# A change to a kernel

A Trainium2 kernel in Tile. Each change is traced through the code before it is run; then its result is given, and at the end why.

## The inputs

The reference program's inputs, by name, type and shape:

~~~text
L0_attn_hidden_states: float32 [16, 512, 256]
L0_attn_W_in: float32 [256, 1024]
L0_attn_conv_w: float32 [4, 512]
L0_attn_conv_b: float32 [512]
L0_attn_W_x: float32 [512, 48]
L0_attn_W_dt: float32 [16, 512]
L0_attn_b_dt: float32 [512]
L0_attn_A_log: float32 [512, 16]
L0_attn_D: float32 [512]
L0_attn_W_out: float32 [512, 256]
L0_ffn_w_gate: float32 [704, 256]
L0_ffn_w_up: float32 [704, 256]
L0_ffn_w_down: float32 [256, 704]
L1_attn_Wq: float32 [256, 256]
L1_attn_bq: float32 [256]
L1_attn_Wk: float32 [256, 256]
L1_attn_bk: float32 [256]
L1_attn_Wv: float32 [256, 256]
L1_attn_bv: float32 [256]
L1_attn_Wo: float32 [256, 256]
L1_attn_bo: float32 [256]
L1_ffn_base_w: float32 [256, 256]
L1_ffn_base_b: float32 [256]
L1_ffn_lora_A: float32 [256, 8]
L1_ffn_lora_B: float32 [8, 8, 256]
L1_ffn_router_w: float32 [8, 256]
L1_ffn_router_b: float32 [8]
~~~

## The kernel

This version passes the check below. Parts that the changes do not touch are left out, as marked.

~~~python
from contextlib import ExitStack
import concourse.bass as bass
import concourse.tile as tile
from concourse import mybir
from concourse._compat import with_exitstack
from concourse.masks import make_identity
F32 = mybir.dt.float32
BF16 = mybir.dt.bfloat16
AF = mybir.ActivationFunctionType
ALU = mybir.AluOpType
AX = mybir.AxisListType
PSUM = bass.MemoryType.PSUM
P = 128
NB, SEQ, D = 16, 512, 256
NC4 = SEQ // P
KD = D // P
DFF = 704
KF = 6
BLK = 16
DI = 512
NDC = DI // P
NS = 16
DTR = 16
DCONV = 4
NH, HD = 16, 16
NE, NR = 8, 8
NX = NE * NR + 1
EPS = 1e-5
MASKED = -1e30
# ... lines 30 to 61 left out
):
    nc = tc.nc
    const = ctx.enter_context(tc.tile_pool(name="const", bufs=1))
    lnp = ctx.enter_context(tc.tile_pool(name="ln", bufs=2))
    ident = const.tile([P, P], F32, name="ident")
    make_identity(nc, ident)
    ones = const.tile([1, P], F32, name="ones")
    nc.gpsimd.memset(ones, 1.0)
    eps = const.tile([P, 1], F32, name="eps")
    nc.gpsimd.memset(eps, EPS)
    xs = []
    for b in range(NB):
        xb = const.tile([P, NC4, D], F32, name=f"x{b}", tag=f"x{b}")
        xs.append(xb)
    def load_x(b):
        nc.sync.dma_start(out=xs[b], in_=hidden[b].rearrange("(c p) d -> p c d", p=P))
    def store_x(b):
        nc.sync.dma_start(out=out[b].rearrange("(c p) d -> p c d", p=P), in_=xs[b])
    def layernorm(b):
        x = xs[b]
        st = lnp.tile([P, NC4, 6], F32, name="st", tag="st")
        mv = lnp.tile([P, NC4, 2], F32, name="mv", tag="mv")
        for c in range(NC4):
            nc.vector.bn_stats(out=st[:, c, :], in_=x[:, c, :])
            nc.vector.bn_aggr(out=mv[:, c, :], in_=st[:, c, :])
        sd = lnp.tile([P, NC4], F32, name="sd", tag="sd")
        nc.scalar.activation(sd, mv[:, :, 1], AF.Sqrt, bias=eps)
        rs = lnp.tile([P, NC4], F32, name="rs", tag="rs")
        nc.vector.reciprocal(rs, sd)
        xh = lnp.tile([P, NC4, D], F32, name="xh", tag="xh")
        for c in range(NC4):
            nc.vector.tensor_scalar(
                xh[:, c, :], x[:, c, :], mv[:, c, 0:1], rs[:, c : c + 1],
                op0=ALU.subtract, op1=ALU.mult,
            )
        return xh
    def transpose_seq(xh, dst, psum_pool, tag):
        for k in range(KD):
            pt = psum_pool.tile([P, SEQ], F32, name="pt", tag=tag)
            for c in range(NC4):
                nc.tensor.transpose(
                    pt[:, c * P : (c + 1) * P], xh[:, c, k * P : (k + 1) * P], ident
                )
            nc.scalar.copy(dst[:, k, :], pt)
    BIG = float(2 ** 22)
    def quantise(pool, src, dst, n):
# ... lines 108 to 110 left out
        ns = pool.tile([P, nb], F32, name="ns", tag="q_ns")
        nc.vector.tensor_reduce(
            ns, s3, axis=AX.X, op=ALU.max, apply_absolute_value=True
        )
        nc.vector.tensor_scalar(ns, ns, -1.0 / 6.0, -1e-12, op0=ALU.mult, op1=ALU.min)
        ri = pool.tile([P, nb], F32, name="ri", tag="q_ri")
        nc.vector.reciprocal(ri, ns)
        nc.vector.tensor_scalar(ri, ri, 2.0 ** -24 - 1.0, None, op0=ALU.mult)
        v = pool.tile([P, n], F32, name="v", tag="q_v")
        v3 = v.rearrange("p (n k) -> p n k", k=BLK)
        nc.vector.tensor_tensor(
            v3, s3, ri.unsqueeze(2).to_broadcast([P, nb, BLK]), op=ALU.mult
        )
        c = pool.tile([P, n], F32, name="c", tag="q_c")
        nc.scalar.activation(c, v, AF.Abs, scale=BIG)
        yield
        nc.vector.scalar_tensor_tensor(v, c, 1.5 * BIG, v, op0=ALU.max, op1=ALU.add)
        nc.vector.scalar_tensor_tensor(v, c, 1.5 * BIG, v, op0=ALU.max, op1=ALU.subtract)
        nc.vector.tensor_tensor(
            d3, v3, ns.unsqueeze(2).to_broadcast([P, nb, BLK]), op=ALU.mult
        )
    def ffn_weights(wpool):
        wgT = wpool.tile([P, KD, DFF], F32, name="wgT")
        wuT = wpool.tile([P, KD, DFF], F32, name="wuT")
        wdT = wpool.tile([P, KF, D], F32, name="wdT")
        with tc.tile_pool(name="wq", bufs=1) as wq, tc.tile_pool(
            name="wq_ps", bufs=2, space=PSUM
        ) as wps:
            nfull = DFF // P
            rest = DFF - nfull * P
            for src, dst in ((w_gate, wgT), (w_up, wuT)):
                raw = wq.tile([P, KF, D], F32, name="raw", tag="raw", bufs=2)
                nc.vector.memset(raw[:, nfull, :], 0.0)
                nc.sync.dma_start(
                    out=raw[:, :nfull, :],
                    in_=src[: nfull * P, :].rearrange("(c p) k -> p c k", p=P),
                )
                nc.sync.dma_start(out=raw[:rest, nfull, :], in_=src[nfull * P :, :])
                q = wq.tile([P, KF, D], F32, name="q", tag="q", bufs=2)
                for _ in quantise(
                    wq, raw.rearrange("p c k -> p (c k)"),
                    q.rearrange("p c k -> p (c k)"), KF * D,
                ):
                    pass
                for k in range(KD):
                    for c0, c1 in ((0, 4), (4, KF)):
                        pt = wps.tile([P, 4, P], F32, name="pt", tag="pt")
                        for c in range(c0, c1):
                            nc.tensor.transpose(
                                pt[:, c - c0, :], q[:, c, k * P : (k + 1) * P], ident
                            )
                        w = min(c1 * P, DFF) - c0 * P
                        nc.scalar.copy(
                            dst[:, k, c0 * P : c0 * P + w],
                            pt.rearrange("p c f -> p (c f)")[:, :w],
                        )
            raw = wq.tile([P, KD, DFF], F32, name="rawd", tag="raw", bufs=2)
            nc.sync.dma_start(out=raw, in_=w_down.rearrange("(c p) k -> p c k", p=P))
            q = wq.tile([P, KD, DFF], F32, name="qd", tag="q", bufs=2)
            for _ in quantise(
                wq, raw.rearrange("p c k -> p (c k)"),
                q.rearrange("p c k -> p (c k)"), KD * DFF,
            ):
                pass
            for f in range(KF):
                fw = min(P, DFF - f * P)
                pt = wps.tile([P, 4, P], F32, name="pt", tag="pt")
                for c in range(KD):
                    nc.tensor.transpose(
                        pt[:fw, c, :], q[:, c, f * P : f * P + fw], ident
                    )
                nc.scalar.copy(
                    wdT[:fw, f, :].rearrange("p (c m) -> p c m", c=KD), pt[:fw, :KD, :]
                )
        return wgT, wuT, wdT
    def ffn_phase(weights, first):
        wgT, wuT, wdT = weights
        HF = DFF // 2
        with tc.tile_pool(name="f", bufs=2) as fp, tc.tile_pool(
            name="f_ps", bufs=2, space=PSUM
        ) as ps:
            xTs, hs, hqs = {}, {}, {}
            def make_x(b):
                xh = layernorm(b)
                xq = fp.tile([P, NC4, D], F32, name="xq", tag="xq")
                yield from quantise(
                    fp, xh.rearrange("p c d -> p (c d)"),
                    xq.rearrange("p c d -> p (c d)"), NC4 * D,
                )
                yield
                xT = fp.tile([P, KD, SEQ], F32, name="xT", tag="xT")
                transpose_seq(xq, xT, ps, "tr")
                xTs[b] = xT
            def make_h(b, pair, j):
                xT, h = xTs[b], hs[b, pair]
                c = pair * 2 + j
                for half in range(2):
                    cols = slice(half * HF, (half + 1) * HF)
                    g = ps.tile([P, HF], F32, name="g", tag="g")
                    u = ps.tile([P, HF], F32, name="u", tag="u")
# ... lines 211 to 216 left out
                    sl = fp.tile([P, HF], F32, name="sl", tag="sl", bufs=3)
                    nc.scalar.activation(sl, g, AF.Silu)
                    nc.vector.tensor_tensor(h[:, j, cols], sl, u, op=ALU.mult)
            def quantise_h(b, pair):
                h = hs.pop((b, pair))
                hq = fp.tile([P, 2, DFF], F32, name="hq", tag="hq")
                hqs[b, pair] = hq
                yield from quantise(
                    fp, h.rearrange("p c f -> p (c f)"),
                    hq.rearrange("p c f -> p (c f)"), 2 * DFF,
                )
            def make_o(b, pair, j):
                hq = hqs[b, pair]
                c = pair * 2 + j
                hT = fp.tile([P, KF, P], F32, name="hT", tag="hT")
                for f0, f1 in ((0, 4), (4, KF)):
                    pt = ps.tile([P, 4, P], F32, name="pt", tag="tr")
# ... lines 234 to 243 left out
                o = ps.tile([P, D], F32, name="o", tag="o")
# ... lines 245 to 259 left out
            units = [(b, pair) for b in range(NB) for pair in range(2)]
            ahead = iter(())
            for n in range(len(units) + 2):
                H = units[n] if n < len(units) else None
                Q = units[n - 1] if 0 <= n - 1 < len(units) else None
                O = units[n - 2] if n >= 2 else None
                if H and H[1] == 0:
                    if first and H[0] + 3 < NB:
                        load_x(H[0] + 3)
                    ahead = make_x(H[0] + 1) if H[0] + 1 < NB else iter(())
                quant = quantise_h(*Q) if Q else iter(())
                if H:
                    hs[H] = fp.tile([P, 2, DFF], F32, name="h", tag="h")
                    make_h(*H, 0)
                next(quant, None)
                if O:
                    make_o(*O, 0)
                next(ahead, None)
                if H:
                    make_h(*H, 1)
                next(quant, None)
                if O:
                    make_o(*O, 1)
                    del hqs[O]
                next(ahead, None)
    def mamba_phase():
        with tc.tile_pool(name="mw", bufs=1) as mw, tc.tile_pool(
            name="m1", bufs=1
        ) as m1, tc.tile_pool(name="m2", bufs=2) as m2, tc.tile_pool(
            name="m_y", bufs=1, space=PSUM
        ) as ps_y, tc.tile_pool(name="m_c", bufs=1, space=PSUM) as ps_c, tc.tile_pool(
            name="m_da", bufs=2, space=PSUM
        ) as ps_da, tc.tile_pool(name="m_ps", bufs=1, space=PSUM) as ps, tc.tile_pool(
            name="m_d", bufs=2, space=bass.MemoryType.DRAM
        ) as md:
            w_in = mw.tile([P, KD, 2 * DI], F32, name="w_in")
            nc.sync.dma_start(out=w_in, in_=W_in.rearrange("(k p) f -> p k f", p=P))
            PW = 80
            w_x = mw.tile([P, NDC, PW], F32, name="w_x")
            nc.vector.memset(w_x, 0.0)
            wx_src = W_x.rearrange("(c p) f -> p c f", p=P)
            for i in range(3):
                nc.sync.dma_start(
                    out=w_x[:, :, 32 * i : 32 * i + 16],
                    in_=wx_src[:, :, 16 * i : 16 * (i + 1)],
                )
            w_dt = mw.tile([DTR, DI], F32, name="w_dt")
            nc.sync.dma_start(out=w_dt, in_=W_dt)
            w_out = mw.tile([P, NDC, D], F32, name="w_out")
            nc.sync.dma_start(out=w_out, in_=W_out.rearrange("(c p) f -> p c f", p=P))
            cw = mw.tile([P, NDC, DCONV], F32, name="cw")
            nc.sync.dma_start(out=cw, in_=conv_wT.rearrange("(c p) k -> p c k", p=P))
            a_neg = mw.tile([P, NDC, NS], F32, name="a_neg")
            nc.sync.dma_start(out=a_neg, in_=A_log.rearrange("(c p) n -> p c n", p=P))
            nc.scalar.activation(a_neg, a_neg, AF.Exp)
            nc.vector.tensor_scalar(a_neg, a_neg, -1.0, None, op0=ALU.mult)
            vecs = {}
            for name, src in (("cb", conv_b), ("bdt", b_dt), ("dsk", D_skip)):
                t = mw.tile([P, NDC], F32, name=name)
                nc.sync.dma_start(out=t, in_=src.rearrange("(c p) -> p c", p=P))
                vecs[name] = t
            dskd = mw.tile([P, NDC, P], F32, name="dskd")
            for c in range(NDC):
                nc.vector.tensor_scalar(
                    dskd[:, c, :], ident, vecs["dsk"][:, c : c + 1], None, op0=ALU.mult
                )
            state, xTs, brows = {}, {}, {}
            def in_proj(xT, f):
                p = ps.tile([P, SEQ], F32, name="p", tag="mm")
                for k in range(KD):
                    nc.tensor.matmul(
                        p, lhsT=w_in[:, k, f * P : (f + 1) * P], rhs=xT[:, k, :],
                        start=(k == 0), stop=(k == KD - 1),
                    )
                return p
            def fetch_b(b, n):
                t = m2.tile([P, SEQ], F32, name="bt", tag="bt", bufs=3)
                nc.sync.dma_start(
                    out=t, in_=state[b][4][n : n + 1, :].to_broadcast([P, SEQ])
                )
                brows[b, n] = t
            def prepare(b):
                xh = layernorm(b)
                yield
                xT = m1.tile([P, KD, SEQ], F32, name="xT", tag="xT", bufs=2)
                transpose_seq(xh, xT, ps, "mm")
                xTs[b] = xT
                yield
                u = m1.tile([P, NDC, SEQ], F32, name="u", tag="u")
                for c in range(NDC):
                    xp = m1.tile([P, SEQ + DCONV - 1], F32, name="xp", tag="xp", bufs=2)
                    nc.gpsimd.memset(xp[:, : DCONV - 1], 0.0)
                    p = in_proj(xT, c)
                    nc.scalar.copy(xp[:, DCONV - 1 :], p)
                    nc.vector.tensor_scalar(
                        u[:, c, :], xp[:, :SEQ], cw[:, c, 0:1], None, op0=ALU.mult
                    )
                    for k in range(1, DCONV):
                        nc.vector.scalar_tensor_tensor(
                            u[:, c, :], xp[:, k : k + SEQ], cw[:, c, k : k + 1], u[:, c, :],
                            op0=ALU.mult, op1=ALU.add,
                        )
                    yield
                for c in range(NDC):
                    nc.scalar.activation(
                        u[:, c, :], u[:, c, :], AF.Silu, bias=vecs["cb"][:, c : c + 1]
                    )
                if b:
                    gate(b - 1)
                yield
                pp = ps.tile([PW, SEQ], F32, name="pp", tag="mm")
                for c in range(NDC):
                    nc.tensor.matmul(
                        pp, lhsT=w_x[:, c, :], rhs=u[:, c, :],
                        start=(c == 0), stop=(c == NDC - 1),
                    )
                proj = m2.tile([PW, SEQ], F32, name="proj", tag="proj")
                nc.scalar.copy(proj, pp)
                bd = md.tile([NS, SEQ], F32, name="bd", tag="bd")
                nc.sync.dma_start(out=bd, in_=proj[32 : 32 + NS, :])
                yield
                dt = m2.tile([P, NDC, SEQ], F32, name="dt", tag="dt")
                dtu = m2.tile([P, NDC, SEQ], F32, name="dtu", tag="dtu")
                for c in range(NDC):
                    p = ps.tile([P, SEQ], F32, name="p", tag="mm")
                    nc.tensor.matmul(
                        p, lhsT=w_dt[:, c * P : (c + 1) * P], rhs=proj[:DTR, :],
                        start=True, stop=True,
                    )
                    bdt = vecs["bdt"][:, c : c + 1]
                    nc.scalar.activation(dt[:, c, :], p, AF.Relu, bias=bdt)
                    e = dtu[:, c, :]
                    nc.scalar.activation(e, p, AF.Abs, bias=bdt)
                    nc.scalar.activation(e, e, AF.Exp, scale=-1.0)
                    if c == 1:
                        yield
                yield
                for c in range(NDC):
                    e = dtu[:, c, :]
                    lg = m1.tile([P, SEQ], F32, name="lg", tag="lg", bufs=2)
                    nc.scalar.activation(lg, e, AF.Ln, bias=1.0)
                    w1 = m1.tile([P, SEQ], F32, name="w1", tag="w1", bufs=2)
                    nc.vector.tensor_scalar(
                        w1, e, 1.0, 1.0, op0=ALU.add, op1=ALU.subtract
                    )
                    nc.vector.scalar_tensor_tensor(
                        lg, w1, 0.0, lg, op0=ALU.is_gt, op1=ALU.mult
                    )
                    nc.gpsimd.tensor_tensor(w1, e, w1, op=ALU.subtract)
                    nc.gpsimd.tensor_tensor(lg, lg, w1, op=ALU.add)
                    nc.gpsimd.tensor_tensor(dt[:, c, :], dt[:, c, :], lg, op=ALU.add)
                    nc.gpsimd.tensor_tensor(e, dt[:, c, :], u[:, c, :], op=ALU.mult)
                    if c == 1:
                        yield
                state[b] = (u, proj, dt, dtu, bd)
            zss = {}
            def gate(b):
                xT = xTs.pop(b)
                zs = m1.tile([P, NDC, SEQ], F32, name="zs", tag="zs")
                for c in range(NDC):
                    p = in_proj(xT, NDC + c)
                    nc.scalar.activation(zs[:, c, :], p, AF.Silu)
                zss[b] = zs
            def finish(b, y):
                zs = zss.pop(b)
                del state[b]
                for half in range(2):
                    cs = slice(2 * half, 2 * half + 2)
                    nc.vector.tensor_tensor(
                        zs[:, cs, :], zs[:, cs, :], y[:, cs, :], op=ALU.mult
                    )
                for t in range(0, NC4, 2):
                    o = ps.tile([P, 2, D], F32, name="o", tag="mm")
                    for j in range(2):
                        for c in range(NDC):
                            nc.tensor.matmul(
                                o[:, j, :], lhsT=zs[:, c, (t + j) * P : (t + j + 1) * P],
                                rhs=w_out[:, c, :], start=(c == 0), stop=(c == NDC - 1),
                            )
                    xc = xs[b][:, t : t + 2, :]
                    nc.vector.tensor_tensor(xc, xc, o, op=ALU.add)
            def c_row(b, n):
                proj = state[b][1]
                p = ps_c.tile([P, SEQ], F32, name="cp", tag="cp")
                nc.tensor.matmul(
                    p, lhsT=ident[64 : 64 + NS, 64 + n : 65 + n].to_broadcast([NS, P]),
                    rhs=proj[64 : 64 + NS, :], start=True, stop=True,
                )
                return p
            for _ in prepare(0):
                pass
            for n in range(2):
                fetch_b(0, n)
            for b in range(NB):
                ahead = prepare(b + 1) if b + 1 < NB else iter(())
                u, _, dt, dtu, _ = state[b]
                y = ps_y.tile([P, NDC, SEQ], F32, name="y", tag="y")
                for c in range(NDC):
                    nc.tensor.matmul(
                        y[:, c, :], lhsT=dskd[:, c, :], rhs=u[:, c, :], start=True, stop=False
                    )
                late = None
                def weigh(h, half, n, cp):
                    nc.vector.tensor_tensor(
                        h, h, cp.unsqueeze(1).to_broadcast([P, 2, SEQ]), op=ALU.mult
                    )
                    for j in range(2):
                        nc.tensor.matmul(
                            y[:, 2 * half + j, :], lhsT=ident, rhs=h[:, j, :],
                            start=False, stop=(n == NS - 1),
                        )
                for n in range(NS):
                    if n + 2 < NS:
                        fetch_b(b, n + 2)
                    bs = brows.pop((b, n))
                    cp = None
                    for half in range(2):
                        cs = slice(2 * half, 2 * half + 2)
                        bx = m2.tile([P, 2, SEQ], F32, name="bx", tag="bx")
                        nc.gpsimd.tensor_tensor(
                            bx, dtu[:, cs, :],
                            bs.unsqueeze(1).to_broadcast([P, 2, SEQ]), op=ALU.mult,
                        )
                        h = m2.tile([P, 2, SEQ], F32, name="h", tag="h", bufs=3)
                        for j in range(2):
                            c = 2 * half + j
                            da = ps_da.tile([P, SEQ], F32, name="da", tag="da")
                            nc.scalar.activation(
                                da, dt[:, c, :], AF.Exp, scale=a_neg[:, c, n : n + 1]
                            )
                            nc.vector.tensor_tensor_scan(
                                h[:, j, :], da, bx[:, j, :], 0.0, op0=ALU.mult, op1=ALU.add
                            )
                        if late:
                            weigh(*late)
                        if half == 0:
                            cp = c_row(b, n)
                        late = (h, half, n, cp)
                    next(ahead, None)
                weigh(*late)
                for _ in ahead:
                    pass
                if b + 1 < NB:
                    for n in range(2):
                        fetch_b(b + 1, n)
                else:
                    gate(b)
                finish(b, y)
    def lora_weights(wpool):
        wb = wpool.tile([P, KD, D], F32, name="lw_base")
        nc.sync.dma_start(out=wb, in_=base_wT.rearrange("(k p) f -> p k f", p=P))
        wr = wpool.tile([P, KD, NE + NR], F32, name="lw_small")
        nc.sync.dma_start(
            out=wr[:, :, :NE], in_=router_wT.rearrange("(k p) f -> p k f", p=P)
        )
        nc.sync.dma_start(
            out=wr[:, :, NE:], in_=lora_A.rearrange("(k p) f -> p k f", p=P)
        )
        lb = wpool.tile([NX, D], F32, name="lw_B")
        nc.sync.dma_start(out=lb[: NE * NR, :], in_=lora_B.rearrange("e r d -> (e r) d"))
        nc.vector.tensor_scalar(
            lb[: NE * NR, :], lb[: NE * NR, :], 2.0, None, op0=ALU.mult
        )
        nc.sync.dma_start(out=lb[NE * NR :, :], in_=base_b.unsqueeze(0))
        br = wpool.tile([1, NE + NR], F32, name="lw_br")
        nc.vector.memset(br, 0.0)
        nc.sync.dma_start(out=br[:, :NE], in_=router_b.unsqueeze(0))
        return wb, wr, lb, br
    def lora_phase(weights, last):
        wb, wr, lb, br = weights
        with tc.tile_pool(name="l", bufs=2) as lp, tc.tile_pool(
            name="l_ps", bufs=2, space=PSUM
        ) as ps:
            def part_g(b):
                xh = layernorm(b)
                xT = lp.tile([P, KD, SEQ], F32, name="xT", tag="xT")
                transpose_seq(xh, xT, ps, "tr")
                sm = ps.tile([P, NC4, NE + NR], F32, name="sm", tag="sm")
                for c in range(NC4):
                    for k in range(KD):
                        nc.tensor.matmul(
                            sm[:, c, :], lhsT=xT[:, k, c * P : (c + 1) * P],
                            rhs=wr[:, k, :], start=(k == 0), stop=False,
                        )
                    nc.tensor.matmul(sm[:, c, :], lhsT=ones, rhs=br, start=False, stop=True)
                s = lp.tile([P, NC4, NE + NR], F32, name="s", tag="s")
                nc.vector.tensor_copy(s, sm)
                lg, mid = s[:, :, :NE], s[:, :, NE:]
                mx = lp.tile([P, NC4], F32, name="mx", tag="mx")
                nc.vector.tensor_reduce(mx, lg, axis=AX.X, op=ALU.max)
                ex = lp.tile([P, NC4, NE], F32, name="ex", tag="ex")
# ... lines 551 to 556 left out
                gt = lp.tile([P, NC4, NE], BF16, name="gt", tag="gt")
# ... lines 558 to 560 left out
                cb = lp.tile([P, NC4, NX], F32, name="cb", tag="cb")
# ... lines 562 to 569 left out
            def part_o(b, xT, cb):
                pt = ps.tile([NX, SEQ], F32, name="pt", tag="ct")
# ... lines 572 to 575 left out
                cT = lp.tile([NX, SEQ], F32, name="cT", tag="cT")
                nc.scalar.copy(cT, pt)
                for c in range(NC4):
                    o = ps.tile([P, D], F32, name="o", tag="o")
# ... lines 580 to 597 left out
    def attn_phase():
        RS, RM = HD, HD + 1
        NJ = NH // 4
        HV = HD + 1
        VW = NH * HV + 16
        EOFF = (0, 512, 896, 1152)
        EW = 1280
        with tc.tile_pool(name="aw", bufs=1) as aw, tc.tile_pool(
            name="a", bufs=2
        ) as ap, tc.tile_pool(name="a_s", bufs=3, space=PSUM) as ps_s, tc.tile_pool(
            name="a_ps", bufs=2, space=PSUM
        ) as ps:
            wqk = []
            for name, w in (("q", Wq), ("k", Wk)):
                t = aw.tile([P, KD, NH, 32], F32, name=f"w{name}")
# ... lines 613 to 620 left out
            for name, w in (("v", Wv), ("o", Wo)):
                t = aw.tile([P, KD, D], F32, name=f"w{name}")
                nc.sync.dma_start(out=t, in_=w.rearrange("(k p) f -> p k f", p=P))
                wvo.append(t)
            bvb = aw.tile([P, D], F32, name="bvb")
            nc.sync.dma_start(out=bvb, in_=bv.unsqueeze(0).to_broadcast([P, D]))
            bob = aw.tile([P, D], F32, name="bob")
            nc.sync.dma_start(out=bob, in_=bo.unsqueeze(0).to_broadcast([P, D]))
            bq_t = aw.tile([P, NJ], F32, name="bq_t")
            nc.vector.memset(bq_t, 0.0)
            bk_t = aw.tile([P, NJ], F32, name="bk_t")
# ... lines 632 to 637 left out
            prow = aw.tile([P, 1], F32, name="prow")
# ... lines 639 to 645 left out
            is_s = aw.tile([P, 1], F32, name="is_s")
            nc.vector.tensor_scalar(is_s, prow, float(RS), None, op0=ALU.is_equal)
            neg_m = aw.tile([P, 1], F32, name="neg_m")
# ... lines 649 to 652 left out
            slope = aw.tile([P, NJ], F32, name="slope")
# ... lines 654 to 660 left out
            pos = aw.tile([P, SEQ], F32, name="pos")
# ... lines 662 to 665 left out
            kadd = aw.tile([P, NJ, SEQ], F32, name="kadd")
# ... lines 667 to 671 left out
            id16 = aw.tile([P, P], BF16, name="id16")
            nc.vector.tensor_copy(id16, ident)
            mask = aw.tile([P, P], BF16, name="mask")
# ... lines 675 to 679 left out
            mask_k = aw.tile([P, P], BF16, name="mask_k")
# ... lines 681 to 686 left out
            for r in range(3):
                if r < 2:
                    mx = aw.tile([P, NC4, 4, 32], F32, name=f"mx{r}")
                    nc.gpsimd.memset(mx, 0.0)
                    mxs.append(mx)
                va = aw.tile([P, NC4, VW], F32, name=f"va{r}")
# ... lines 693 to 695 left out
            def project(b):
# ... lines 697 to 700 left out
                xT = ap.tile([P, KD, SEQ], F32, name="xT", tag="xT")
                transpose_seq(xh, xT, ps, "mm")
                yield
                for half in range(2):
                    p = ps.tile([P, 2, D], F32, name="p", tag="mm")
# ... lines 706 to 722 left out
                for j in range(NJ):
                    cols = slice(j * P, (j + 1) * P)
                    p = ps.tile([P, SEQ], F32, name="p", tag="mm")
# ... lines 726 to 730 left out
                    q = ap.tile([P, SEQ], F32, name="q", tag="q", bufs=6)
# ... lines 732 to 736 left out
                    p = ps.tile([P, SEQ], F32, name="p", tag="mm")
# ... lines 738 to 742 left out
                    kk = ap.tile([P, SEQ], F32, name="kk", tag="kk", bufs=6)
# ... lines 744 to 746 left out
            def peak_step(b, j, part, pair):
                q, k = qs[b, j], ks[b, j]
                mx = mxs[(b * NJ + j) % 2]
                s = ps_s.tile([P, 2, SEQ], F32, name="s", tag="s")
# ... lines 751 to 772 left out
            def peak_rows(b, j):
                mx = mxs[(b * NJ + j) % 2]
                p = ps.tile([P, SEQ], F32, name="p", tag="mm")
                for t in range(NC4):
                    nc.tensor.transpose(
                        p[:, t * P : (t + 1) * P],
                        mx[:, t, :, :].rearrange("p i e -> p (i e)"), ident,
                    )
                q = qs[b, j]
                nc.vector.tensor_tensor(q, q, p, op=ALU.add)
            def weigh_step(b, j, part, pair, eT):
                q, k = qs[b, j], ks[b, j]
                s = ps_s.tile([P, 2, SEQ], F32, name="s", tag="s")
# ... lines 786 to 809 left out
            def apply_part(b, j, eT, o, chunks):
                va = vas[b % 3]
                for c in chunks:
                    for i in range(4):
                        h = 4 * j + i
                        nc.tensor.matmul(
                            o[32 * i : 32 * i + 32, c * P :],
                            lhsT=va[:, c, h * HV : h * HV + 32],
                            rhs=eT[:, i, EOFF[c] : EOFF[c] + SEQ - c * P],
                            start=(c == 0), stop=(c == NC4 - 1),
                        )
            def divide(j, o, os):
                oT = ap.tile([P, SEQ], F32, name="oT", tag="oT")
                nc.scalar.copy(oT, o)
                yield
                p = ps.tile([P, NC4, 4, 32], F32, name="p", tag="mm")
# ... lines 826 to 830 left out
                ri = ap.tile([P, NC4, 4], F32, name="ri", tag="ri")
# ... lines 832 to 838 left out
            def close(b, os):
                oT = ap.tile([P, KD, SEQ], F32, name="oTk", tag="oTk", bufs=1)
                for k in range(KD):
                    p = ps.tile([P, SEQ], F32, name="p", tag="mm")
# ... lines 843 to 848 left out
                for half in range(2):
                    r = ps.tile([P, 2, D], F32, name="r", tag="mm")
# ... lines 851 to 865 left out
            def aside(n):
                for _ in range(n):
                    while side:
                        if next(side[0], side) is side:
                            side.pop(0)
                            continue
                        break
                    else:
                        next(ahead, None)
            for u in range(len(units) + 2):
                A = units[u] if u < len(units) else None
                C = units[u - 1] if 0 <= u - 1 < len(units) else None
                Dn = units[u - 2] if u >= 2 else None
                if A and A[1] == 0:
                    for _ in ahead:
                        pass
                    ahead = project(A[0] + 1) if A[0] + 1 < NB else iter(())
                steps = [(part, pair) for part in range(3) for pair in range(2)]
                if C:
                    eTs[C] = ap.tile([P, 4, EW], F32, name="eT", tag="eT")
                if Dn:
                    if Dn[1] == 0:
                        oss[Dn[0]] = ap.tile([P, NC4, D], F32, name="os", tag="os")
                    o = ps.tile([P, SEQ], F32, name="o", tag="mm")
                    apply_part(*Dn, eTs[Dn], o, (0, 1))
                for n, (part, pair) in enumerate(steps):
                    if A:
                        peak_step(*A, part, pair)
                    if n == 0:
                        if C:
                            peak_rows(*C)
                        if Dn:
                            apply_part(*Dn, eTs[Dn], o, (2, 3))
                            side.append(divide(Dn[1], o, oss[Dn[0]]))
                            aside(1)
                            del eTs[Dn]
                            if Dn[1] == NJ - 1:
                                side.append(close(Dn[0], oss.pop(Dn[0])))
                    if C:
                        weigh_step(*C, part, pair, eTs[C])
# ... lines 906 to 909 left out
    with tc.tile_pool(name="fw", bufs=1) as fw:
        weights = ffn_weights(fw)
        ffn_phase(weights, True)
        mamba_phase()
        ffn_phase(weights, False)
    lw = ctx.enter_context(tc.tile_pool(name="lw", bufs=1))
    weights = lora_weights(lw)
    lora_phase(weights, False)
    attn_phase()
    lora_phase(weights, True)
_INS = [
    "L0_attn_hidden_states",
# ... lines 922 to 948 left out
_TRANSPOSED = {"L0_attn_conv_w", "L1_ffn_base_w", "L1_ffn_router_w"}
_OUTS = [((NB, SEQ, D), "float32")]
def kernel(**inputs):
# ... lines 952 to 958 left out
    for name in _INS:
# ... lines 960 to 962 left out
        args.append(
            nc.dram_tensor(
# ... lines 965 to 967 left out
    for i, (shape, dtype) in enumerate(_OUTS):
        dt = _mybir.dt.from_np(_np.dtype(dtype))
        args.append(nc.dram_tensor(f"out_{i}_dram", shape, dt, kind="ExternalOutput").ap())
# ... lines 971 to 976 left out
~~~

## The check

Each version is built for the chip and then run in the instruction-level simulator with its race detector on. The run must end, and the outputs must be finite and agree with the reference within bounds. A version can fail by a data race, a semaphore race, a deadlock, NaN or inf, wrong values, a read of memory that it has not written, or a refusal by the build. The simulator fills memory that was never written with NaN and refuses most reads of bytes that still belong to an earlier tile. Tile gives a tile its slot at its first write; tiles of one tag take their slots in the order in which the code first writes them, while other ready work may be reordered; a deadlock over slots is found when the kernel is built. The race detector takes semaphore waits and drains, with what follows from them, as order. Queue order serves between TensorE's matmuls and transposes, except in the row-tile case below; on another engine it does not order a compute instruction's write after an earlier compute instruction's read, whatever the distance. It also counts as data races, when nothing orders them, two engines on one PSUM bank and 32-partition quadrant, reads included; two matmuls from different row tiles of one tiling mode into one bank and quadrant; and two Pool instructions in which different Q7 cores both read or both write the same 16 partitions, the cores being counted from each operand's start partition. A wait on an engine's compute instruction covers its earlier compute instructions. Most reads of SBUF or PSUM bytes last written under another tensor's name are refused, padding included.

## Change 1, to the kernel above

~~~diff
--- before.py
+++ after.py
@@ -292,10 +292,16 @@
         ) as ps_da, tc.tile_pool(name="m_ps", bufs=1, space=PSUM) as ps, tc.tile_pool(
             name="m_d", bufs=2, space=bass.MemoryType.DRAM
         ) as md:
+            def act(out, in_, func, **kw):
+                return tc.keep_in_program_order(nc.scalar.activation(out, in_, func, **kw))
+            def exp_set():
+                tc.keep_in_program_order(
+                    nc.scalar.preload_act_table_set("natural_log_exp_and_others")
+                )
+            exp_set()
             w_in = mw.tile([P, KD, 2 * DI], F32, name="w_in")
             nc.sync.dma_start(out=w_in, in_=W_in.rearrange("(k p) f -> p k f", p=P))
-            PW = 80
-            w_x = mw.tile([P, NDC, PW], F32, name="w_x")
+            w_x = mw.tile([P, NDC, P], F32, name="w_x")
             nc.vector.memset(w_x, 0.0)
             wx_src = W_x.rearrange("(c p) f -> p c f", p=P)
             for i in range(3):
@@ -303,15 +309,16 @@
                     out=w_x[:, :, 32 * i : 32 * i + 16],
                     in_=wx_src[:, :, 16 * i : 16 * (i + 1)],
                 )
-            w_dt = mw.tile([DTR, DI], F32, name="w_dt")
-            nc.sync.dma_start(out=w_dt, in_=W_dt)
+            w_dt = mw.tile([P, DI], F32, name="w_dt")
+            nc.vector.memset(w_dt, 0.0)
+            nc.sync.dma_start(out=w_dt[:DTR, :], in_=W_dt)
             w_out = mw.tile([P, NDC, D], F32, name="w_out")
             nc.sync.dma_start(out=w_out, in_=W_out.rearrange("(c p) f -> p c f", p=P))
             cw = mw.tile([P, NDC, DCONV], F32, name="cw")
             nc.sync.dma_start(out=cw, in_=conv_wT.rearrange("(c p) k -> p c k", p=P))
             a_neg = mw.tile([P, NDC, NS], F32, name="a_neg")
             nc.sync.dma_start(out=a_neg, in_=A_log.rearrange("(c p) n -> p c n", p=P))
-            nc.scalar.activation(a_neg, a_neg, AF.Exp)
+            act(a_neg, a_neg, AF.Exp)
             nc.vector.tensor_scalar(a_neg, a_neg, -1.0, None, op0=ALU.mult)
             vecs = {}
             for name, src in (("cb", conv_b), ("bdt", b_dt), ("dsk", D_skip)):
@@ -319,13 +326,25 @@
                 nc.sync.dma_start(out=t, in_=src.rearrange("(c p) -> p c", p=P))
                 vecs[name] = t
             dskd = mw.tile([P, NDC, P], F32, name="dskd")
+            cwd = mw.tile([P, NDC, DCONV, P], F32, name="cwd")
             for c in range(NDC):
                 nc.vector.tensor_scalar(
                     dskd[:, c, :], ident, vecs["dsk"][:, c : c + 1], None, op0=ALU.mult
                 )
-            state, xTs, brows = {}, {}, {}
+                for k in range(DCONV):
+                    nc.vector.tensor_scalar(
+                        cwd[:, c, k, :], ident, cw[:, c, k : k + 1], None, op0=ALU.mult
+                    )
+            xps = []
+            for i in range(2):
+                xp = mw.tile([P, SEQ + DCONV - 1], F32, name=f"xp{i}")
+                nc.gpsimd.memset(xp[:, : DCONV - 1], 0.0)
+                xps.append(xp)
+            state, xTs, zss, brows, norms = {}, {}, {}, {}, {}
+            def mm():
+                return ps.tile([P, SEQ], F32, name="p", tag="mm")
             def in_proj(xT, f):
-                p = ps.tile([P, SEQ], F32, name="p", tag="mm")
+                p = mm()
                 for k in range(KD):
                     nc.tensor.matmul(
                         p, lhsT=w_in[:, k, f * P : (f + 1) * P], rhs=xT[:, k, :],
@@ -338,88 +357,123 @@
                     out=t, in_=state[b][4][n : n + 1, :].to_broadcast([P, SEQ])
                 )
                 brows[b, n] = t
+            def stats(b):
+                x = xs[b]
+                st = m1.tile([P, NC4, 6], F32, name="st", tag="st")
+                mv = m1.tile([P, NC4, 2], F32, name="mv", tag="mv", bufs=2)
+                for c in range(NC4):
+                    nc.vector.bn_stats(out=st[:, c, :], in_=x[:, c, :])
+                    nc.vector.bn_aggr(out=mv[:, c, :], in_=st[:, c, :])
+                norms[b] = mv
+            def norm_scale(b):
+                mv = norms[b]
+                r = m1.tile([P, NC4], F32, name="r", tag="r")
+                act(r, mv[:, :, 1], AF.Ln, bias=eps)
+                act(r, r, AF.Exp, scale=-0.5)
+                v = m1.tile([P, NC4], F32, name="v", tag="v")
+                g = m1.tile([P, NC4], F32, name="g", tag="g")
+                nm = m1.tile([P, NC4], F32, name="nm", tag="nm")
+                nc.gpsimd.tensor_scalar(v, mv[:, :, 1], EPS, None, op0=ALU.add)
+                nc.gpsimd.tensor_tensor(g, r, r, op=ALU.mult)
+                nc.gpsimd.tensor_tensor(g, g, v, op=ALU.mult)
+                nc.gpsimd.tensor_scalar(g, g, -0.5, 1.5, op0=ALU.mult, op1=ALU.add)
+                nc.gpsimd.tensor_tensor(r, r, g, op=ALU.mult)
+                nc.gpsimd.tensor_tensor(nm, mv[:, :, 0], r, op=ALU.mult)
+                nc.gpsimd.tensor_scalar(nm, nm, -1.0, None, op0=ALU.mult)
+                norms[b] = (r, nm)
             def prepare(b):
-                xh = layernorm(b)
+                if b not in norms:
+                    stats(b)
+                    yield
+                norm_scale(b)
+                yield
+                r, nm = norms.pop(b)
+                xh = m1.tile([P, NC4, D], F32, name="xh", tag="xh")
+                for c in range(NC4):
+                    act(
+                        xh[:, c, :], xs[b][:, c, :], AF.Identity,
+                        bias=nm[:, c : c + 1], scale=r[:, c : c + 1],
+                    )
                 yield
                 xT = m1.tile([P, KD, SEQ], F32, name="xT", tag="xT", bufs=2)
-                transpose_seq(xh, xT, ps, "mm")
+                for k in range(KD):
+                    p = mm()
+                    for c in range(NC4):
+                        nc.tensor.transpose(
+                            p[:, c * P : (c + 1) * P], xh[:, c, k * P : (k + 1) * P], ident
+                        )
+                    yield
+                    act(xT[:, k, :], p, AF.Copy)
                 xTs[b] = xT
-                yield
                 u = m1.tile([P, NDC, SEQ], F32, name="u", tag="u")
                 for c in range(NDC):
-                    xp = m1.tile([P, SEQ + DCONV - 1], F32, name="xp", tag="xp", bufs=2)
-                    nc.gpsimd.memset(xp[:, : DCONV - 1], 0.0)
                     p = in_proj(xT, c)
-                    nc.scalar.copy(xp[:, DCONV - 1 :], p)
-                    nc.vector.tensor_scalar(
-                        u[:, c, :], xp[:, :SEQ], cw[:, c, 0:1], None, op0=ALU.mult
-                    )
-                    for k in range(1, DCONV):
-                        nc.vector.scalar_tensor_tensor(
-                            u[:, c, :], xp[:, k : k + SEQ], cw[:, c, k : k + 1], u[:, c, :],
-                            op0=ALU.mult, op1=ALU.add,
-                        )
                     yield
-                for c in range(NDC):
-                    nc.scalar.activation(
-                        u[:, c, :], u[:, c, :], AF.Silu, bias=vecs["cb"][:, c : c + 1]
-                    )
+                    xp = xps[c % 2]
+                    act(xp[:, DCONV - 1 :], p, AF.Copy)
+                    p = mm()
+                    for k in range(DCONV):
+                        nc.tensor.matmul(
+                            p, lhsT=cwd[:, c, k, :], rhs=xp[:, k : k + SEQ],
+                            start=(k == 0), stop=(k == DCONV - 1),
+                        )
+                    yield
+                    act(u[:, c, :], p, AF.Identity, bias=vecs["cb"][:, c : c + 1])
                 if b:
-                    gate(b - 1)
-                yield
-                pp = ps.tile([PW, SEQ], F32, name="pp", tag="mm")
+                    zs = m1.tile([P, NDC, SEQ], F32, name="zs", tag="zs")
+                    xTz = xTs.pop(b - 1)
+                    for c in range(NDC):
+                        p = in_proj(xTz, NDC + c)
+                        yield
+                        act(zs[:, c, :], p, AF.Copy)
+                if b + 1 < NB:
+                    stats(b + 1)
+                act(u, u, AF.Silu)
+                if b:
+                    act(zs, zs, AF.Silu)
+                    zss[b - 1] = zs
+                exp_set()
+                p = mm()
                 for c in range(NDC):
                     nc.tensor.matmul(
-                        pp, lhsT=w_x[:, c, :], rhs=u[:, c, :],
+                        p, lhsT=w_x[:, c, :], rhs=u[:, c, :],
                         start=(c == 0), stop=(c == NDC - 1),
                     )
-                proj = m2.tile([PW, SEQ], F32, name="proj", tag="proj")
-                nc.scalar.copy(proj, pp)
+                yield
+                proj = m2.tile([P, SEQ], F32, name="proj", tag="proj")
+                act(proj, p, AF.Copy)
                 bd = md.tile([NS, SEQ], F32, name="bd", tag="bd")
                 nc.sync.dma_start(out=bd, in_=proj[32 : 32 + NS, :])
-                yield
                 dt = m2.tile([P, NDC, SEQ], F32, name="dt", tag="dt")
                 dtu = m2.tile([P, NDC, SEQ], F32, name="dtu", tag="dtu")
-                for c in range(NDC):
-                    p = ps.tile([P, SEQ], F32, name="p", tag="mm")
-                    nc.tensor.matmul(
-                        p, lhsT=w_dt[:, c * P : (c + 1) * P], rhs=proj[:DTR, :],
-                        start=True, stop=True,
-                    )
-                    bdt = vecs["bdt"][:, c : c + 1]
-                    nc.scalar.activation(dt[:, c, :], p, AF.Relu, bias=bdt)
-                    e = dtu[:, c, :]
-                    nc.scalar.activation(e, p, AF.Abs, bias=bdt)
-                    nc.scalar.activation(e, e, AF.Exp, scale=-1.0)
-                    if c == 1:
+                state[b] = (u, proj, dt, dtu, bd)
+                for half in range(2):
+                    cs = slice(2 * half, 2 * half + 2)
+                    for c in (2 * half, 2 * half + 1):
+                        p = mm()
+                        nc.tensor.matmul(
+                            p, lhsT=w_dt[:, c * P : (c + 1) * P], rhs=proj,
+                            start=True, stop=True,
+                        )
                         yield
-                yield
-                for c in range(NDC):
-                    e = dtu[:, c, :]
-                    lg = m1.tile([P, SEQ], F32, name="lg", tag="lg", bufs=2)
-                    nc.scalar.activation(lg, e, AF.Ln, bias=1.0)
-                    w1 = m1.tile([P, SEQ], F32, name="w1", tag="w1", bufs=2)
-                    nc.vector.tensor_scalar(
-                        w1, e, 1.0, 1.0, op0=ALU.add, op1=ALU.subtract
-                    )
+                        bdt = vecs["bdt"][:, c : c + 1]
+                        act(dt[:, c, :], p, AF.Relu, bias=bdt)
+                        act(dtu[:, c, :], p, AF.Abs, bias=bdt)
+                    e = dtu[:, cs, :]
+                    w = m1.tile([P, 2, SEQ], F32, name="w", tag="w")
+                    lg = m1.tile([P, 2, SEQ], F32, name="lg", tag="lg")
+                    act(e, e, AF.Exp, scale=-1.0)
+                    act(w, e, AF.Identity, bias=1.0)
+                    act(lg, w, AF.Ln)
                     nc.vector.scalar_tensor_tensor(
-                        lg, w1, 0.0, lg, op0=ALU.is_gt, op1=ALU.mult
-                    )
-                    nc.gpsimd.tensor_tensor(w1, e, w1, op=ALU.subtract)
-                    nc.gpsimd.tensor_tensor(lg, lg, w1, op=ALU.add)
-                    nc.gpsimd.tensor_tensor(dt[:, c, :], dt[:, c, :], lg, op=ALU.add)
-                    nc.gpsimd.tensor_tensor(e, dt[:, c, :], u[:, c, :], op=ALU.mult)
-                    if c == 1:
-                        yield
-                state[b] = (u, proj, dt, dtu, bd)
-            zss = {}
-            def gate(b):
-                xT = xTs.pop(b)
-                zs = m1.tile([P, NDC, SEQ], F32, name="zs", tag="zs")
-                for c in range(NDC):
-                    p = in_proj(xT, NDC + c)
-                    nc.scalar.activation(zs[:, c, :], p, AF.Silu)
-                zss[b] = zs
+                        lg, w, 1.0, lg, op0=ALU.is_gt, op1=ALU.mult
+                    )
+                    nc.vector.scalar_tensor_tensor(
+                        w, w, 1.0, e, op0=ALU.subtract, op1=ALU.subtract
+                    )
+                    nc.gpsimd.tensor_tensor(lg, lg, w, op=ALU.subtract)
+                    nc.gpsimd.tensor_tensor(dt[:, cs, :], dt[:, cs, :], lg, op=ALU.add)
+                    nc.gpsimd.tensor_tensor(e, dt[:, cs, :], u[:, cs, :], op=ALU.mult)
             def finish(b, y):
                 zs = zss.pop(b)
                 del state[b]
@@ -439,17 +493,16 @@
                     xc = xs[b][:, t : t + 2, :]
                     nc.vector.tensor_tensor(xc, xc, o, op=ALU.add)
             def c_row(b, n):
-                proj = state[b][1]
                 p = ps_c.tile([P, SEQ], F32, name="cp", tag="cp")
                 nc.tensor.matmul(
-                    p, lhsT=ident[64 : 64 + NS, 64 + n : 65 + n].to_broadcast([NS, P]),
-                    rhs=proj[64 : 64 + NS, :], start=True, stop=True,
+                    p, lhsT=ident[:, 64 + n : 65 + n].to_broadcast([P, P]),
+                    rhs=state[b][1], start=True, stop=True,
                 )
                 return p
             for _ in prepare(0):
                 pass
-            for n in range(2):
-                fetch_b(0, n)
+            fetch_b(0, 0)
+            fetch_b(0, 1)
             for b in range(NB):
                 ahead = prepare(b + 1) if b + 1 < NB else iter(())
                 u, _, dt, dtu, _ = state[b]
@@ -480,30 +533,33 @@
                             bx, dtu[:, cs, :],
                             bs.unsqueeze(1).to_broadcast([P, 2, SEQ]), op=ALU.mult,
                         )
-                        h = m2.tile([P, 2, SEQ], F32, name="h", tag="h", bufs=3)
+                        h = m2.tile([P, 2, SEQ], F32, name="h", tag="h", bufs=4)
                         for j in range(2):
                             c = 2 * half + j
                             da = ps_da.tile([P, SEQ], F32, name="da", tag="da")
-                            nc.scalar.activation(
-                                da, dt[:, c, :], AF.Exp, scale=a_neg[:, c, n : n + 1]
-                            )
+                            act(da, dt[:, c, :], AF.Exp, scale=a_neg[:, c, n : n + 1])
                             nc.vector.tensor_tensor_scan(
                                 h[:, j, :], da, bx[:, j, :], 0.0, op0=ALU.mult, op1=ALU.add
                             )
+                            if j == 0:
+                                next(ahead, None)
                         if late:
                             weigh(*late)
                         if half == 0:
                             cp = c_row(b, n)
                         late = (h, half, n, cp)
-                    next(ahead, None)
                 weigh(*late)
                 for _ in ahead:
                     pass
                 if b + 1 < NB:
-                    for n in range(2):
-                        fetch_b(b + 1, n)
+                    fetch_b(b + 1, 0)
+                    fetch_b(b + 1, 1)
                 else:
-                    gate(b)
+                    zs = m1.tile([P, NDC, SEQ], F32, name="zs", tag="zs")
+                    xTz = xTs.pop(b)
+                    for c in range(NDC):
+                        act(zs[:, c, :], in_proj(xTz, NDC + c), AF.Silu)
+                    zss[b] = zs
                 finish(b, y)
     def lora_weights(wpool):
         wb = wpool.tile([P, KD, D], F32, name="lw_base")
@@ -907,10 +963,24 @@
                         aside(1)
             while side:
                 aside(1)
+    fd = ctx.enter_context(
+        tc.tile_pool(name="fd", bufs=1, space=bass.MemoryType.DRAM)
+    )
+    kept = []
     with tc.tile_pool(name="fw", bufs=1) as fw:
         weights = ffn_weights(fw)
+        for i, w in enumerate(weights):
+            d = fd.tile([P, w.shape[1], w.shape[2]], F32, name=f"wd{i}")
+            nc.sync.dma_start(out=d, in_=w)
+            kept.append(d)
         ffn_phase(weights, True)
-        mamba_phase()
+    mamba_phase()
+    with tc.tile_pool(name="fw2", bufs=1) as fw:
+        weights = []
+        for i, d in enumerate(kept):
+            w = fw.tile([P, d.shape[1], d.shape[2]], F32, name=f"wk{i}")
+            nc.sync.dma_start(out=w, in_=d)
+            weights.append(w)
         ffn_phase(weights, False)
     lw = ctx.enter_context(tc.tile_pool(name="lw", bufs=1))
     weights = lora_weights(lw)
~~~

### Trace

1. Hunks in order.
- H1: `act` and `exp_set` pin ScalarE work in program order; `w_x` widens from 80 to 128 columns.
- H2: `w_dt` becomes [128, 512], memset, DMA into `[:16]`.
- H3: `a_neg` Exp goes through `act`.
- H4: new `cwd` [128,4,4,128], two fixed `xp` tiles, helper `mm()` on PSUM tag "mm" (bufs=1).
- H5: `stats`, `norm_scale` and a rewritten `prepare`: convolution by matmul, gate moved inside, `proj` 128 rows, tags st, mv, r, v, g, nm, xh, w, lg in m1.
- H6: `c_row` uses K=128.
- H7: `h` bufs 4; `next(ahead)` at every j==0, 32 per batch; inline gate for the last b.
- H8: DRAM pool `fd`; wgT, wuT, wdT are stored whole, then reloaded into pool `fw2` after `mamba_phase`.

2. H8, who writes the bytes of each stored weight. The new read is `nc.sync.dma_start(out=d, in_=w)` with `w` the full tile.
- wgT and wuT, [128, 2, 704]: for (c0,c1)=(0,4), w = 512, columns 0:512; for (4,6), w = min(768,704) − 512 = 192, columns 512:704. All 128 partitions, both k. Fully written.
- wdT, [128, 6, 256]: the only writer is `nc.scalar.copy(wdT[:fw, f, :]..., pt[:fw, :KD, :])` with `fw = min(P, DFF - f * P)`. f=0: 128. f=4: min(128,192) = 128. f=5: 704 − 640 = 64.
Is `wdT[64:128, 5, :]` written anywhere? `ffn_weights` is printed in full. Its one memset is on `raw[:, nfull, :]`, not on wdT. So 64 partitions × 1024 bytes have no writer under that name, and the new DMA reads them.

3. What those bytes hold. The `fw` pool opens at the start of the kernel. Either the bytes are fresh and hold the NaN fill, or they were used by an earlier tile and the read is refused. In both cases the DMA of `wd2` reads memory the kernel has not written as wdT, and the check names that as a failure. It depends only on the last `wdT` copy, so it runs before or early in the first `ffn_phase`. The reload `wk2` would carry the same bytes back; the rows of wdT that `make_o` reads are in left-out lines, so whether NaN would reach an output cannot be told from the printed code.

4. SBUF during mamba, KiB per partition.
- const: 16×4 = 64, plus ident, ones, eps, about 65.1.
- ln: xh 2×4, about 8.5 with the small tags.
- mw: w_in 8, w_x 2, w_dt 2, w_out 4, dskd 2, cwd 8, xp 2×2060 B ≈ 4.1, small about 0.5: 30.6.
- m1: xh 4, xT 8, u 8, zs 8, w 4, lg 4, small about 0.5: 36.5.
- m2: bt 6, proj 4, dt 16, dtu 16, bx 8, h 16: 66.
The total is about 206.7, near the limit, so in bytes with small tiles at 32-byte steps: const 65536+512+512+32 = 66592; ln 2×(96+32+32+32+4096) = 8576; mw 8192+2048+2048+4096+64+256+96+2048+8192+4160 = 31200; m1 32768+4096+96+64+128 = 37152; m2 67584. The m1 figure needs checking: 36 KiB = 36864, plus 288 = 37152, which agrees. Sum 211104. The Trainium skill page "SBUF — State Buffer" gives about 208 KiB usable. The margin is about 1,700 bytes. It fits, but narrowly; coarser padding of the roughly twenty small tiles would use most of it. `fw` (17 KiB) is closed by then, which is what makes room.

5. PSUM: y 4 banks, cp 1, da 2, mm 1, total 8, as before. Each `mm()` tile is one bank and each matmul writes 512 columns.

6. Slot order on "mm". Every allocation in `prepare` is written by TensorE, then `yield`, then read by an `act` before the next `mm()`. In the convolution, `act(xp..., p, AF.Copy)` precedes the next `mm()` in program order. Yields for prepare(1): norm 1, xh 1, transposes 2, u 8, zs 4, proj 1, dt 4 = 21, below 32, so `prepare` ends inside the n-loop and `finish` finds "mm" free. For prepare(0), `b not in norms` adds `stats(0)`; later batches get stats from `stats(b + 1)`.

7. Can pinned ScalarE order close a cycle on `u` (bufs=1)? u(b+1) is first written by `act(u[:, 0, :], p, AF.Identity...)`. Readers of u(b) are the dskd matmuls at the head of batch b and the Pool multiply in prepare(b). Both come earlier in program order and need y(b), freed by finish(b−1), also earlier. zs(b) waits on finish(b−1); xT(b+1) reuses the slot of xT(b−1), last read in prepare(b); r, nm and xh are read before their successors are written. dt, dtu and proj with two slots wait on batch b−1. Every wait points backward in program order, so no cycle forms.

8. New operands.
- `xp`: columns 0:3 are memset once, columns 3:515 come from the copy; k=3 reads 3:515, in range.
- `w_x` is zeroed in full, so all 128 rows of `proj` are written and finite. The zero rows 16:128 of `w_dt` cancel the rest.
- `c_row` selects row 64+n, which `w_x[:, :, 64:80]` fills.
- Pool operands in `norm_scale` and the softplus are SBUF tiles starting at partition 0, all written before being read.
- `mv` of batch b+1 reads xs[b+1], which mamba changes only in finish(b+1).

9. Values. The convolution is Σ cw[k]·xp[k:k+512] plus cb, then Silu, as before. xh = x·r − mean·r, with r from exp(−0.5·ln(var+eps)) and one Newton step r(1.5 − 0.5·v·r²). Softplus: w = 1+e, lg = ln(w)·[w>1], w ← (w−1)−e, lg − w = lg + e − (w−1), which equals the old `lg + (e - w1)`. The Silus sit between `exp_set()` calls; the skill page "ScalarE: Activation LUTs" states that the compiler places a table load before each activation that needs one.

10. DRAM order. Each `d` is a pool tile written by one DMA and read by one DMA, a dependency Tile tracks. Shapes [128,2,704] twice and [128,6,256] match on reload.

11. Weighing. The read of `wdT[64:128, 5, :]` in step 2 occurs on every schedule and comes first at run time. A build refusal would precede it, but step 4 leaves about 1,700 bytes spare and steps 6 and 7 found no cycle. The forecast is a failure by reading unwritten memory in the store of `wd2`; a NaN report on that same DMA is the next most likely form.

Verdict before the run: it reads memory that it has not written, or goes out of bounds (chance of passing: 14 in 100).

### Result

The version read memory that it had not written, or went out of bounds.

~~~text
RuntimeError: Attempt to read data for sbuf tensor wdT_93 (id: 27) accessed memory that's partially uninitialized
~~~

## Trying a fix

Steps 2 and 3 found this fault. The message's `wdT_93` is the tile `wdT`, and "partially uninitialized" is its block `wdT[64:128, 5, :]`, read by the store into `wd2`. The numbers 93 and 27 are only identifiers. A zero fill of block 5 gives every stored byte a writer.

~~~diff
--- before.py
+++ after.py
@@ -134,4 +134,5 @@
         wuT = wpool.tile([P, KD, DFF], F32, name="wuT")
         wdT = wpool.tile([P, KF, D], F32, name="wdT")
+        nc.vector.memset(wdT[:, KF - 1, :], 0.0)
         with tc.tile_pool(name="wq", bufs=1) as wq, tc.tile_pool(
             name="wq_ps", bufs=2, space=PSUM
~~~

The memset covers all 128 partitions of block 5; the later ScalarE copy overwrites its first 64, an overlap that Tile orders. Blocks 0 to 4 are already full, so the store has no unwritten byte left. No tile is added, so the space total stays. The main risk is that the early stop hid a fault in the rewritten `mamba_phase` or the reload, which the first run may not have reached; the trace found none there. Chance of passing: 85 in 100.

The patched version passed the check.

The pass confirms that block 5 of `wdT` was the only fault the check finds in this version; the patched version was not run on a chip. The patch cures it and keeps the whole change. It gives up little: the memset also fills rows 0 to 63, so the copy for f = 5 must follow it. Storing and reloading only the written rows would be another place, which no run tested.

## Why change 1 failed

The rule is the check's: most reads of memory that the version has not written fail it, this DMA's among them, whether or not the value is used later. Before the change nothing read those rows: the kernel passed with the same gap, so the reader in `make_o`, left out of the print, takes only the written rows. On a chip (not run) the DMA would carry stale bytes to DRAM and back, and they should reach no output.

The trace in hindsight. Step 2 decided it. Step 7's list of the readers of `u(b)` is incomplete: the `w_x` matmuls in `prepare(b)` read it too (`rhs=u[:, c, :]`); so does `act(u, u, AF.Silu)` there. These too come earlier in program order. Step 7 is also wrong that both of its readers need `y(b)`: the dskd matmuls write it, but the Pool multiply in `prepare(b)` does not touch it. Its conclusion stands. Step 9's placing of the Silus between `exp_set()` calls fails for the last batch: its four gate Silus come after the last such call. The values do not turn on this, since the build places the table loads that activations need. The first result settles step 11's alternative: the read was refused as uninitialized, with no NaN report. The build was accepted, which bears out the fit in step 4 and the absence of slot cycles in steps 6 and 7. Step 4's byte sum recounts to 211104 from the printed tile shapes with Tile's 32-byte padding. Step 3 left `make_o` open because its lines are left out, though the original's pass already showed that it skips the unwritten rows. The trace named no second fault, and the pass of the patched version shows none.

To carry over. When a change adds a read of an existing tile, such as a whole-tile DMA, check that its writers together cover every partition and column it reads. Look at the last loop trip too, where a size such as 704 leaves a 64-row remainder; rows that earlier readers skipped may now be read.
